# A change to a kernel

A Trainium2 kernel in raw Bass. Each change is traced through the code before it is run; then its result is given, and at the end why.

## The inputs

The reference program's inputs, by name, type and shape:

~~~text
x: float32 [16, 128, 128]
ctx_1024: float32 [16, 128, 128]
L0_xattn_Wq: float32 [128, 128]
L0_xattn_bq: float32 [128]
L0_xattn_Wk: float32 [128, 128]
L0_xattn_bk: float32 [128]
L0_xattn_Wv: float32 [128, 128]
L0_xattn_bv: float32 [128]
L0_xattn_Wo: float32 [128, 128]
L0_xattn_bo: float32 [128]
L0_ffn_router_w: float32 [128, 8]
L0_ffn_router_b: float32 [8]
L0_ffn_w1: float32 [8, 128, 1024]
L0_ffn_b1: float32 [8, 1024]
L0_ffn_w2: float32 [8, 512, 128]
L0_ffn_b2: float32 [8, 128]
~~~

## The kernel

This version passes the check below. Parts that the changes do not touch are left out, as marked.

~~~python
import concourse.bass as bass
from concourse import mybir
from contextlib import ExitStack
B = 16
S = 128
D = 128
HEADS = 16
HD = D // HEADS
E = 8
F = 512
PAIRS = B // 2
TOKENS = B * S
PAGES = TOKENS // S
TILES = PAGES + E - 1
PARTS = 3
SLOTS = 6
ROWS = SLOTS * HD
HALF = HEADS // 2
EPS = 1e-5
def xattn_ffn(nc, x, ctx_in, wq, wk, wv, wo, bq, bk, bv, bo, rw, rb, w1, b1, w2, b2, out):
    f32, bf16, f16 = mybir.dt.float32, mybir.dt.bfloat16, mybir.dt.float16
    i32, u32 = mybir.dt.int32, mybir.dt.uint32
    ALU = mybir.AluOpType
    ACT = mybir.ActivationFunctionType
    X = mybir.AxisListType.X
    qk_dram = nc.dram_tensor("qk_stacked", (B, 2, ROWS, 2, HALF * S), bf16).ap()
    rows_dram = nc.dram_tensor("token_rows", (TOKENS, 2 * D), f32).ap()
    with ExitStack() as stack:
        def sb(name, shape, dt=f32):
            return stack.enter_context(nc.sbuf_tensor(name, shape, dt))
        def sem(name):
            return stack.enter_context(nc.semaphore(name))
# ... lines 33 to 37 left out
        pick = sb("pick", [128, HALF, S], bf16)
        count = sb("count", [128, 128])
        expert_of = sb("expert_of", [128, 1])
        token_no = sb("token_no", [128, 2])
        eps = sb("eps", [128, 1])
        power = sb("power", [128, B])
        wq_sb, wk_sb, wv_sb, wo_sb = (sb(n, [128, 128]) for n in ("wq_sb", "wk_sb", "wv_sb", "wo_sb"))
        bq_sb, bk_sb, bv_sb = (sb(n, [128, 1]) for n in ("bq_sb", "bk_sb", "bv_sb"))
        bo_sb = sb("bo_sb", [128, D])
        rw_sb = sb("rw_sb", [128, E])
        rb_sb = sb("rb_sb", [128, E])
        w1_sb = sb("w1_sb", [128, E * 2 * F])
        b1_sb = sb("b1_sb", [128, E * 2 * F])
        w2_sb = sb("w2_sb", [128, E * F])
        b2_sb = sb("b2_sb", [128, E * D])
        x_all = sb("x_all", [128, B, D])
        ctx_all = sb("ctx_all", [128, B, D])
        v_all = sb("v_all", [128, B, D])
        xb_all = x_all
        bv_cols = sb("bv_cols", [128, 128])
        obias = sb("obias", [128, D])
        stats1 = sb("stats1", [128, B, 6])
        mv1 = sb("mv1", [128, B, 2])
        var1 = sb("var1", [128, B])
        rstd1 = sb("rstd1", [128, B])
        staged = [sb(f"staged{u}", [128, 4, D]) for u in range(2)]
        stagedT = [sb(f"stagedT{u}", [128, 4 * S]) for u in range(2)]
        qkf = [sb(f"qkf{u}", [128, 2, 2 * S]) for u in range(2)]
        resid = [sb(f"resid{u}", [128, 2, 2 * S]) for u in range(2)]
        parts = [sb(f"parts{u}", [128, 2 * SLOTS, 2 * S], bf16) for u in range(2)]
        qk = [sb(f"qk{u}", [128, 2, HALF, S], bf16) for u in range(2)]
        rowmax = [sb(f"rowmax{u}", [128, HEADS]) for u in range(2)]
        maxres = [sb(f"maxres{u}", [128, HEADS]) for u in range(2)]
        maxparts = [sb(f"maxparts{u}", [128, 2, 8, HALF], bf16) for u in range(2)]
        maxT = [sb(f"maxT{u}", [128, S], bf16) for u in range(2)]
# ... lines 73 to 111 left out
        up = [sb(f"up{u}", [128, F]) for u in range(2)]
        gate = [sb(f"gate{u}", [128, F]) for u in range(2)]
        sig = [sb(f"sig{u}", [128, F]) for u in range(2)]
        hid = [sb(f"hid{u}", [128, F]) for u in range(2)]
        hidT = [sb(f"hidT{u}", [128, F]) for u in range(2)]
        base = [sb(f"base{u}", [128, D]) for u in range(2)]
        final = [sb(f"final{u}", [128, D]) for u in range(2)]
        bank = [stack.enter_context(nc.psum_tensor(f"bank{n}", [128, 512], f32)) for n in range(8)]
        in_x, in_ctx, in_w, in_ffn = sem("in_x"), sem("in_ctx"), sem("in_w"), sem("in_ffn")
        consts = sem("consts")
        x_var, x_rstd = sem("x_var"), sem("x_rstd")
        obias_mm, bv_ready, obias_ready, xb_ready = sem("obias_mm"), sem("bv_ready"), sem("obias_ready"), sem("xb_ready")
        staged_ok, T_mm, T_ok = sem("staged_ok"), sem("T_mm"), sem("T_ok")
        P_mm, V_mm = sem("P_mm"), sem("V_mm")
        qkf_ok, high_ok, v_ok = sem("qkf_ok"), sem("high_ok"), sem("v_ok")
        resid_ok, parts_ok = sem("resid_ok"), sem("parts_ok")
        qk_out = [sem("qk_out0"), sem("qk_out1")]
        qk_in = [sem("qk_in0"), sem("qk_in1")]
        a_mm, max_ok, maxparts_ok, maxT_mm, maxT_ok = (
            sem(n) for n in ("a_mm", "max_ok", "maxparts_ok", "maxT_mm", "maxT_ok"))
        b_mm, probs_ok, vpad_ok, pv_mm, oT_ok, o_mm, att_ok, attT_mm, attT_ok, wo_mm = (
# ... lines 133 to 143 left out
        gotT_mm, gotT_ok, h_mm, gate_ok, up_ok, sig_ok, hid_ok, hidT_mm, hidT_ok, y_mm, base_ok, final_ok = (
            sem(n) for n in ("gotT_mm", "gotT_ok", "h_mm", "gate_ok", "up_ok", "sig_ok", "hid_ok",
                             "hidT_mm", "hidT_ok", "y_mm", "base_ok", "final_ok"))
        N_IN_W = 12
        N_IN_FFN = 4
        def wait(eng, s, value):
            if isinstance(value, int) and value <= 0:
                return
            eng.wait_ge(s, value)
        def run_front(ahead, step):
            def both(eng):
                ahead(0, 0)
                for u in range(2):
                    ahead(u + 1, 1 - u)
                    step(u, u, 0)
                with eng.Fori(1, PAIRS // 2 - 1) as i:
                    for u in range(2):
                        ahead(2 * i + u + 1, 1 - u)
                        step(2 * i + u, u, i)
                ahead(PAIRS - 1, 1)
                step(PAIRS - 2, 0, PAIRS // 2 - 1)
                step(PAIRS - 1, 1, PAIRS // 2 - 1)
            return both
        def run_slots(eng, slot_fn):
            def peeled(b):
                slot_fn(b, b // 2, b % 2, 0 <= b < B, b + 1 < B, 1 <= b <= B, 2 <= b <= B + 1)
            for b in range(-1, 4):
                peeled(b)
            with eng.Fori(2, PAIRS - 1) as p:
                for u in range(2):
                    slot_fn(2 * p + u, p, u, True, True, True, True)
            for b in range(B - 2, B + 2):
                peeled(b)
        def run_tiles(eng, step_fn):
            def peeled(j):
                step_fn(j, j // 2, j % 2, lambda k: 0 <= j + k < TILES)
            for j in range(4):
                peeled(j)
            with eng.Fori(2, (TILES - 3) // 2) as i:
                for u in range(2):
                    step_fn(2 * i + u, i, u, lambda k: True)
            for j in range(2 * ((TILES - 3) // 2), TILES + 2):
                peeled(j)
        block = stack.enter_context(nc.Block())
        @block.sync
        def _(sp):
            sp.dma_start(x_all[:, :, :], x.rearrange("b t d -> t b d")).then_inc(in_x, 16)
            sp.dma_start(ctx_all[:, :, :], ctx_in.rearrange("b t d -> t b d")).then_inc(in_ctx, 16)
            for dst, src in ((wq_sb, wq), (wk_sb, wk), (wv_sb, wv), (wo_sb, wo), (rw_sb, rw),
                             (bq_sb, bq), (bk_sb, bk), (bv_sb, bv)):
                sp.dma_start(dst[:, :], src).then_inc(in_w, 16)
            sp.dma_start(bo_sb[:, :], bo.partition_broadcast(128)).then_inc(in_w, 16)
            sp.dma_start(rb_sb[:, :], rb.partition_broadcast(128)).then_inc(in_w, 16)
            with sp.Fori(0, PAIRS // 2) as i:
                for u in range(2):
                    pair = 2 * i + u
                    sp.wait_ge(parts_ok, 2 * pair + 2)
                    for v in range(2):
                        dst = qk_dram[bass.ds(2 * pair + v, 1), :, :, :, :].rearrange(
                            "o q (r d) p (i t) -> (d p i) (o q r) t", r=SLOTS, t=S)
                        sp.dma_start(dst, parts[u][:, :, v * S:(v + 1) * S]).then_inc(qk_out[u], 16)
            def load_qk(b, u):
                for p in range(2):
                    src = qk_dram[bass.ds(b, 1), :, :, p, :].rearrange("o q k f -> k (o q) f")
                    dst = qk[u][64 * p:64 * p + ROWS, :, :, :].rearrange("k q i t -> k q (i t)")
                    sp.dma_start(dst, src).then_inc(qk_in[u], 16)
            for u in range(2):
                sp.wait_ge(qk_out[u], 32 * (PAIRS // 2))
            def slot_fn(b, p, u, now, nxt, prev, prev2):
                if nxt:
                    wait(sp, b_mm, 4 * b)
                    load_qk(b + 1, 1 - u)
                if prev2:
                    sp.wait_ge(x2n_ok, b - 1)
                    sp.dma_start(rows_dram[bass.ds((b - 2) * S, S), :],
                                 rows[u][:, :, :].rearrange("t a d -> t (a d)")).then_inc(rows_out[u], 16)
            run_slots(sp, slot_fn)
        @block.gpsimd
        def _(pool):
            g = nc.gpsimd
# ... lines 224 to 227 left out
            g.memset(power[:, :], -0.5)
            g.memset(eps[:, :], EPS)
            g.memset(seen[:, :], 0.0)
            for u in range(2):
                g.memset(maxparts[u][:, :, :, :], 0.0)
                g.memset(vpad[u][:, :, :], 0.0)
            pool.drain()
# ... lines 235 to 243 left out
                g.memset(vpad[u][:, :, HD:HD + 1], 1.0)
            pool.drain()
            g.tensor_copy(ident_bf[:, :], ident[:, :]).then_inc(consts, 1)
            pool.wait_ge(x_var, 1)
            g.tensor_scalar(var1[:, :], mv1[:, :, 1], EPS, None, ALU.add)
            pool.drain()
            g.tensor_tensor(rstd1[:, :], var1[:, :], power[:, :], ALU.pow).then_inc(x_rstd, 1)
            for p in range(2):
                for a in range(PARTS):
                    g.affine_select(out=pick[:, :, :], in_=pick[:, :, :], compare_op=ALU.not_equal,
# ... lines 254 to 263 left out
            with pool.Fori(0, PAIRS // 2) as i:
                for u in range(2):
                    pair = 2 * i + u
                    pool.wait_ge(high_ok, pair + 1)
                    g.tensor_tensor(resid[u][:, :, :], qkf[u][:, :, :], parts[u][:, 0::SLOTS, :],
                                    ALU.subtract).then_inc(resid_ok, 1)
            pool.wait_ge(obias_ready, 1)
            g.tensor_tensor(xb_all[:, :, :], x_all[:, :, :],
                            obias[:, :].unsqueeze(1).to_broadcast([128, B, D]), ALU.add).then_inc(xb_ready, 1)
            pool.wait_ge(v_ok, PAIRS)
            def slot_fn(b, p, u, now, nxt, prev, prev2):
                if nxt:
                    wait(pool, pv_mm, 4 * b)
                    g.tensor_copy(vpad[1 - u][:, :, 0:HD],
                                  v_all[:, bass.ds(b + 1, 1), :].rearrange("k o (h c) -> k (o h) c", h=HEADS)
                                  ).then_inc(vpad_ok, 1)
                if prev:
                    pool.wait_ge(x2_var, b)
                    g.tensor_tensor(var2[1 - u][:, :], mv2[1 - u][:, 1:2], eps[:, :], ALU.add)
                    pool.drain()
                    g.tensor_tensor(rstd2[1 - u][:, :], var2[1 - u][:, :], power[:, 0:1],
                                    ALU.pow).then_inc(x2_rstd, 1)
            run_slots(pool, slot_fn)
            pool.wait_ge(index_ok, 1)
            for u in range(2):
                pool.wait_ge(rows_out[u], 16 * PAIRS)
            def gather(j, u):
                g.tensor_copy(gather_at[u][:, :], from_row[:, bass.ds(j, 1)])
                pool.drain()
                g.indirect_dma_start(got[u][:, :], None, rows_dram[:, :],
                                     bass.IndirectOffsetOnAxis(gather_at[u][:, :], 0)).then_inc(gathered[u], 16)
            gather(0, 0)
            gather(1, 1)
            pool.wait_ge(in_ffn, 16 * N_IN_FFN)
            def step_fn(j, i, u, has):
                if has(0):
# ... lines 300 to 302 left out
                    g.tensor_tensor(base[u][:, :], got[u][:, 0:D], b2_sb[:, bass.ds(e * D, D)],
                                    ALU.add).then_inc(base_ok, 1)
                if has(2):
                    pool.wait_ge(gotT_mm, j + 1)
                    pool.wait_ge(base_ok, j + 1)
                    gather(j + 2, u)
                if has(-2):
                    wait(pool, scattered[u], 16 * (i - 1))
                    pool.wait_ge(final_ok, j - 1)
                    g.tensor_copy(scatter_at[u][:, :], to_row[:, bass.ds(j - 2, 1)])
                    pool.drain()
# ... lines 314 to 317 left out
            for u in range(2):
                pool.wait_ge(scattered[u], 16 * ((TILES - u + 1) // 2))
        @block.scalar
        def _(act):
            a = nc.scalar
            act.dma_start(w1_sb[:, :].rearrange("p (e f) -> p e f", e=E), w1.rearrange("e p f -> p e f")).then_inc(in_ffn, 16)
            act.dma_start(w2_sb[:, :].rearrange("p (g d) -> p g d", d=D), w2.rearrange("e (c p) d -> p (e c) d", p=128)).then_inc(in_ffn, 16)
            act.dma_start(b1_sb[:, :], b1.partition_broadcast(128)).then_inc(in_ffn, 16)
            act.dma_start(b2_sb[:, :], b2.partition_broadcast(128)).then_inc(in_ffn, 16)
            act.wait_ge(in_w, 160)
            def evac_T(pair, u):
                act.wait_ge(T_mm, pair + 1)
                wait(act, V_mm, pair - 1)
                a.copy(stagedT[u][:, :], bank[u][:, :]).then_inc(T_ok, 1)
            def evac_P(pair, u, half):
                act.wait_ge(P_mm, pair + 1)
                wait(act, resid_ok, pair - 1)
                a.activation(qkf[u][:, 0, :], bank[2 + u][:, 0:2 * S], ACT.Identity, bias=bq_sb[:, 0:1])
                a.activation(qkf[u][:, 1, :], bank[2 + u][:, 2 * S:4 * S], ACT.Identity,
                             bias=bk_sb[:, 0:1]).then_inc(qkf_ok, 1)
                act.wait_ge(qkf_ok, pair + 1)
                wait(act, qk_out[u], 32 * half)
                a.copy(parts[u][:, 0::SLOTS, :], qkf[u][:, :, :]).then_inc(high_ok, 1)
                act.wait_ge(V_mm, pair + 1)
                a.copy(v_all[:, bass.ds(2 * pair, 2), :].rearrange("k b d -> k (b d)"),
                       bank[4 + u][:, 0:2 * D]).then_inc(v_ok, 1)
            run_front(evac_T, evac_P)(act)
            def slot_fn(b, p, u, now, nxt, prev, prev2):
                if prev:
                    act.wait_ge(pv_mm, 4 * b)
                    wait(act, o_mm, b - 1)
                    a.copy(oT[:, :], bank[4][:, :]).then_inc(oT_ok, 1)
                def exps(f):
                    act.wait_ge(b_mm, 4 * b + f + 1)
                    wait(act, pv_mm, 4 * b + f - 3)
                    a.activation(probsT[f][:, :], bank[2 + f % 2][:, :], ACT.Exp,
                                 scale=float(HD) ** -0.5).then_inc(probs_ok, 1)
                if now:
                    exps(0)
                    exps(1)
                if prev2:
                    act.wait_ge(x2T_mm, b - 1)
                    wait(act, lg_mm, b - 2)
                    a.copy(x2T[:, :], bank[7][:, 0:S]).then_inc(x2T_ok, 1)
                if prev:
                    act.wait_ge(attT_mm, b)
                    wait(act, wo_mm, b - 1)
                    a.copy(attT[:, :], bank[6][:, 0:S]).then_inc(attT_ok, 1)
                if now:
                    exps(2)
                    exps(3)
                if nxt:
                    act.wait_ge(maxT_mm, b + 2)
                    a.copy(maxT[1 - u][:, :], bank[6][:, 0:S // 2].bitcast(bf16)).then_inc(maxT_ok, 1)
            run_slots(act, slot_fn)
            def step_fn(j, i, u, has):
                if has(1):
                    act.wait_ge(gotT_mm, j + 2)
                    wait(act, h_mm, j)
                    a.copy(gotT[1 - u][:, :], bank[6][:, 0:S]).then_inc(gotT_ok, 1)
                if has(0):
                    act.wait_ge(gate_ok, j + 1)
                    wait(act, hid_ok, j - 1)
                    a.activation(sig[u][:, :], gate[u][:, :], ACT.Sigmoid).then_inc(sig_ok, 1)
                if has(-1):
                    act.wait_ge(hidT_mm, j)
                    wait(act, y_mm, j - 2)
                    a.copy(hidT[1 - u][:, :], bank[5 - u][:, :]).then_inc(hidT_ok, 1)
            act.wait_ge(gotT_mm, 1)
            a.copy(gotT[0][:, :], bank[6][:, 0:S]).then_inc(gotT_ok, 1)
            run_tiles(act, step_fn)
        @block.vector
        def _(dve):
            v = nc.vector
            dve.wait_ge(in_x, 16)
            for b in range(B):
                v.bn_stats(stats1[:, b, :], x_all[:, b, :])
            dve.drain()
            for b in range(B):
                last = v.bn_aggr(mv1[:, b, :], stats1[:, b, :])
            last.then_inc(x_var, 1)
            dve.wait_ge(consts, 1)
            dve.wait_ge(in_w, 16 * 10)
            v.tensor_scalar(bv_cols[:, :], ones[:, :], bv_sb[:, 0:1], None, ALU.mult).then_inc(bv_ready, 1)
            dve.wait_ge(in_ctx, 16)
            dve.wait_ge(x_rstd, 1)
            def stage(pair, u):
                wait(dve, T_mm, pair - 1)
                for k in range(2):
                    b = bass.ds(2 * pair + k, 1)
                    v.tensor_scalar(staged[u][:, k, :], x_all[:, b, :].rearrange("t o d -> t (o d)"),
                                    mv1[:, b, 0:1].rearrange("t o d -> t (o d)"), rstd1[:, b],
                                    ALU.subtract, ALU.mult)
                v.tensor_copy(staged[u][:, 2:4, :], ctx_all[:, bass.ds(2 * pair, 2), :]).then_inc(staged_ok, 1)
            def split(pair, u, half):
                s = parts[u]
                dve.wait_ge(high_ok, pair + 1)
                dve.wait_ge(resid_ok, pair + 1)
                v.tensor_copy(s[:, 1::SLOTS, :], resid[u][:, :, :])
                v.tensor_copy(s[:, 3:5, :], s[:, 0:1, :].to_broadcast([128, 2, 2 * S]))
                v.tensor_copy(s[:, 8:12:3, :], s[:, 6:7, :].to_broadcast([128, 2, 2 * S]))
                dve.drain()
                v.tensor_tensor(s[:, 2:11:8, :], resid[u][:, :, :], s[:, 1::SLOTS, :], ALU.subtract
                                ).then_inc(parts_ok, 1)
                v.tensor_copy(s[:, 5:10:4, :], s[:, 1::SLOTS, :]).then_inc(parts_ok, 1)
            run_front(stage, split)(dve)
            dve.wait_ge(obias_mm, 1)
            v.tensor_tensor(obias[:, :], bank[6][:, 0:D], bo_sb[:, :], ALU.add).then_inc(obias_ready, 1)
            dve.wait_ge(xb_ready, 1)
            def slot_fn(b, p, u, now, nxt, prev, prev2):
                w = 1 - u
                if prev2:
                    dve.wait_ge(x2_rstd, b - 1)
                    v.tensor_scalar(rows[u][:, 1, :], rows[u][:, 0, :], mv2[u][:, 0:1], rstd2[u][:, 0:1],
                                    ALU.subtract, ALU.mult).then_inc(x2n_ok, 1)
                if prev:
                    dve.wait_ge(o_mm, b)
                    wait(dve, attT_mm, b - 1)
                    o = bank[5][:, :].rearrange("t (h c) -> t h c", c=32)
                    v.reciprocal(rsum[:, :], o[:, :, HD])
# ... lines 438 to 441 left out
                def maxes(f):
                    dve.wait_ge(a_mm, 4 * b + f + 5)
                    v.tensor_reduce(rowmax[w][:, 4 * f:4 * f + 4],
                                    bank[f % 2][:, :].rearrange("t (j k) -> t j k", j=4), X, ALU.max
                                    ).then_inc(max_ok, 1)
# ... lines 447 to 503 left out
                                    ).then_inc(routed, 1)
                if prev:
                    dve.wait_ge(wo_mm, b)
                    wait(dve, rows_out[w], 16 * (p - 1 + u))
                    v.tensor_tensor(rows[w][:, 0, :], bank[7][:, 0:D],
                                    xb_all[:, bass.ds(b - 1, 1), :].rearrange("t o d -> t (o d)"), ALU.add)
                    dve.drain()
                    v.bn_stats(stats2[:, :], rows[w][:, 0, :])
                    dve.drain()
                    v.bn_aggr(mv2[w][:, :], stats2[:, :]).then_inc(x2_var, 1)
            run_slots(dve, slot_fn)
            dve.wait_ge(table_mm, 1)
            v.tensor_copy(table[:, :], bank[0][:, 0:128])
            v.tensor_scalar(occ[:, :], bank[0][:, 0:1], 0.5, None, ALU.is_gt)
            v.tensor_scalar(occ_bf[:, :], bank[0][:, 0:1], 0.5, None, ALU.is_gt).then_inc(occ_ok, 1)
            dve.wait_ge(tileno_mm, 1)
            v.tensor_copy(tile_of[:, :], bank[1][:, 0:1])
# ... lines 521 to 532 left out
            def step_fn(j, i, u, has):
                if has(0):
                    e = dve.value_load(tile_expert[0:1, bass.ds(j, 1)], min_val=0, max_val=E - 1)
                    dve.wait_ge(h_mm, j + 1)
                    v.tensor_tensor(gate[u][:, :], bank[1 + 2 * u][:, :],
                                    b1_sb[:, bass.ds(e * (2 * F) + F, F)], ALU.add).then_inc(gate_ok, 1)
                    v.tensor_tensor(up[u][:, :], bank[2 * u][:, :],
                                    b1_sb[:, bass.ds(e * (2 * F), F)], ALU.add).then_inc(up_ok, 1)
                if has(-2):
                    dve.wait_ge(y_mm, j - 1)
                    dve.wait_ge(base_ok, j - 1)
                    wait(dve, scattered[u], 16 * (i - 1))
                    v.tensor_tensor(final[u][:, :], bank[7][:, 0:D], base[u][:, :], ALU.add).then_inc(final_ok, 1)
                if has(0):
                    dve.wait_ge(sig_ok, j + 1)
                    dve.wait_ge(up_ok, j + 1)
                    wait(dve, hidT_mm, j - 1)
                    v.tensor_tensor(hid[u][:, :], up[u][:, :], sig[u][:, :], ALU.mult).then_inc(hid_ok, 1)
            run_tiles(dve, step_fn)
        @block.tensor
        def _(pe):
            t = nc.tensor
            pe.wait_ge(consts, 1)
            pe.wait_ge(in_w, 160)
            def transposes(pair, u):
                pe.wait_ge(staged_ok, pair + 1)
                wait(pe, T_ok, pair - 1)
                for k in range(4):
                    last = t.transpose(bank[u][:, k * S:(k + 1) * S], staged[u][:, k, :], ident[:, :])
                last.then_inc(T_mm, 1)
            def project(pair, u, half):
                pe.wait_ge(T_ok, pair + 1)
                wait(pe, qkf_ok, pair - 1)
                t.matmul(bank[2 + u][:, 0:2 * S], wq_sb[:, :], stagedT[u][:, 0:2 * S], start=True, stop=True)
                t.matmul(bank[2 + u][:, 2 * S:4 * S], wk_sb[:, :], stagedT[u][:, 2 * S:4 * S],
                         start=True, stop=True).then_inc(P_mm, 1)
                wait(pe, v_ok, pair - 1)
                for k in range(2):
                    last = t.matmul(bank[4 + u][:, k * D:(k + 1) * D], stagedT[u][:, (2 + k) * S:(3 + k) * S],
                                    wv_sb[:, :], start=True, stop=True)
                last.then_inc(V_mm, 1)
            run_front(transposes, project)(pe)
            pe.wait_ge(bv_ready, 1)
            t.matmul(bank[6][:, 0:D], bv_cols[:, :], wo_sb[:, :], start=True, stop=True).then_inc(obias_mm, 1)
            pe.wait_ge(qkf_ok, PAIRS)
            pe.wait_ge(v_ok, PAIRS)
            pe.wait_ge(obias_ready, 1)
            pe.wait_ge(consts, 2)
            def slot_fn(b, p, u, now, nxt, prev, prev2):
                w = 1 - u
                def scores_for_max(f):
                    if f == 0:
                        pe.wait_ge(qk_in[w], 32 * (p + 1 + u))
                    wait(pe, max_ok, 4 * b + f + 3)
                    lo = 64 * (f // 2)
                    for j in range(4):
                        i = 4 * (f % 2) + j
                        last = t.matmul(bank[f % 2][:, j * S:(j + 1) * S], qk[w][lo:lo + ROWS, 0, i, :],
                                        qk[w][lo:lo + ROWS, 1, i, :], start=True, stop=True)
                    last.then_inc(a_mm, 1)
                def scores_T(f):
                    if f == 0:
                        pe.wait_ge(maxT_ok, b + 1)
                    wait(pe, probs_ok, 4 * b + f - 1)
                    lo = 64 * (f // 2)
                    for j in range(4):
                        i = 4 * (f % 2) + j
                        dst = bank[2 + f % 2][:, j * S:(j + 1) * S]
                        t.matmul(dst, qk[u][lo:lo + ROWS, 1, i, :], qk[u][lo:lo + ROWS, 0, i, :],
                                 start=True, stop=False)
                        last = t.matmul(dst, pick[lo:lo + ROWS, i, :], maxT[u][lo:lo + ROWS, :],
                                        start=False, stop=True)
                    last.then_inc(b_mm, 1)
                def times_v(f):
                    pe.wait_ge(probs_ok, 4 * b + f + 1)
                    if f == 0:
                        pe.wait_ge(vpad_ok, b + 1)
                    for j in range(4):
                        last = t.matmul(bank[4][32 * j:32 * j + 32, f * S:(f + 1) * S], vpad[u][:, 4 * f + j, :],
                                        probsT[f][:, j * S:(j + 1) * S], start=True, stop=True)
                    last.then_inc(pv_mm, 1)
                if now:
                    scores_T(0)
                if prev:
                    pe.wait_ge(oT_ok, b)
                    if u == 0:
                        wait(pe, rank_read, p - 1)
                    for f in range(4):
                        last = t.transpose(bank[5][:, f * S:(f + 1) * S], oT[:, f * S:(f + 1) * S], ident[:, :])
# ... lines 622 to 684 left out
            def tile_T(j, u, i):
                pe.wait_ge(gathered[u], 16 * (i + 1))
                t.transpose(bank[6][:, 0:S], got[u][:, D:2 * D], ident[:, :]).then_inc(gotT_mm, 1)
            tile_T(0, 0, 0)
            def step_fn(j, i, u, has):
# ... lines 690 to 699 left out
                if has(-2):
# ... lines 701 to 703 left out
                    for c in range(4):
                        last = t.matmul(bank[7][:, 0:D], hidT[u][:, c * 128:(c + 1) * 128],
                                        w2_sb[:, bass.ds(e2 * F + c * D, D)], start=(c == 0), stop=(c == 3))
                    last.then_inc(y_mm, 1)
                if has(-1):
                    pe.wait_ge(hid_ok, j)
                    for c in range(4):
                        last = t.transpose(bank[5 - u][:, c * 128:(c + 1) * 128],
                                           hid[1 - u][:, c * 128:(c + 1) * 128], ident[:, :])
                    last.then_inc(hidT_mm, 1)
            run_tiles(pe, step_fn)
def kernel(x, ctx_1024, L0_xattn_Wq, L0_xattn_bq, L0_xattn_Wk, L0_xattn_bk, L0_xattn_Wv, L0_xattn_bv,
# ... lines 716 to 720 left out
    order = np.arange(D).reshape(HEADS, HD).T.reshape(-1)
    arrays = {
        "x": x, "ctx": ctx_1024,
        "wq": np.asarray(L0_xattn_Wq)[order].T, "wk": np.asarray(L0_xattn_Wk)[order].T,
        "wv": np.asarray(L0_xattn_Wv).T, "wo": np.asarray(L0_xattn_Wo).T,
        "bq": np.asarray(L0_xattn_bq)[order].reshape(D, 1), "bk": np.asarray(L0_xattn_bk)[order].reshape(D, 1),
        "bv": np.asarray(L0_xattn_bv).reshape(D, 1), "bo": L0_xattn_bo,
        "rw": L0_ffn_router_w, "rb": L0_ffn_router_b,
        "w1": L0_ffn_w1, "b1": np.asarray(L0_ffn_b1).reshape(-1),
        "w2": L0_ffn_w2, "b2": np.asarray(L0_ffn_b2).reshape(-1),
    }
    arrays = {n: np.ascontiguousarray(a) for n, a in arrays.items()}
    nc = bacc.Bacc("TRN2", target_bir_lowering=False, num_devices=1)
    args = [nc.dram_tensor(n, a.shape, mybir.dt.from_np(a.dtype), kind="ExternalInput").ap()
            for n, a in arrays.items()]
    out = nc.dram_tensor("out", (TOKENS, D), mybir.dt.float32, kind="ExternalOutput").ap()
# ... lines 737 to 740 left out
~~~

## The check

Each version is built for the chip and then run in the instruction-level simulator with its race detector on. The run must end, and the outputs must be finite and agree with the reference within bounds. A version can fail by a data race, a semaphore race, a deadlock, NaN or inf, wrong values, a read of memory that it has not written, or a refusal by the build. The simulator fills memory that was never written with NaN and refuses most reads of bytes that still belong to an earlier tile. The race detector takes semaphore waits and drains, with what follows from them, as order. Queue order serves between TensorE's matmuls and transposes, except in the row-tile case below; on another engine it does not order a compute instruction's write after an earlier compute instruction's read, whatever the distance. It also counts as data races, when nothing orders them, two engines on one PSUM bank and 32-partition quadrant, reads included; two matmuls from different row tiles of one tiling mode into one bank and quadrant; and two Pool instructions in which different Q7 cores both read or both write the same 16 partitions, the cores being counted from each operand's start partition. A wait on an engine's compute instruction covers its earlier compute instructions. Most reads of SBUF or PSUM bytes last written under another tensor's name are refused, padding included.

## Change 1, to the kernel above

~~~diff
--- before.py
+++ after.py
@@ -12,18 +12,20 @@
 TOKENS = B * S
 PAGES = TOKENS // S
 TILES = PAGES + E - 1
+FIRST = 4
 PARTS = 3
 SLOTS = 6
 ROWS = SLOTS * HD
+DEPTH = 64
 HALF = HEADS // 2
 EPS = 1e-5
-def xattn_ffn(nc, x, ctx_in, wq, wk, wv, wo, bq, bk, bv, bo, rw, rb, w1, b1, w2, b2, out):
+def xattn_ffn(nc, x, ctx_in, columns, row_vectors, w1, b1, w2, b2, out):
     f32, bf16, f16 = mybir.dt.float32, mybir.dt.bfloat16, mybir.dt.float16
     i32, u32 = mybir.dt.int32, mybir.dt.uint32
     ALU = mybir.AluOpType
     ACT = mybir.ActivationFunctionType
     X = mybir.AxisListType.X
-    qk_dram = nc.dram_tensor("qk_stacked", (B, 2, ROWS, 2, HALF * S), bf16).ap()
+    qk_dram = nc.dram_tensor("qk_stacked", (PAIRS, 2, ROWS, 2, HALF, 2 * S), bf16).ap()
     rows_dram = nc.dram_tensor("token_rows", (TOKENS, 2 * D), f32).ap()
     with ExitStack() as stack:
         def sb(name, shape, dt=f32):
@@ -41,11 +43,12 @@
         token_no = sb("token_no", [128, 2])
         eps = sb("eps", [128, 1])
         power = sb("power", [128, B])
-        wq_sb, wk_sb, wv_sb, wo_sb = (sb(n, [128, 128]) for n in ("wq_sb", "wk_sb", "wv_sb", "wo_sb"))
-        bq_sb, bk_sb, bv_sb = (sb(n, [128, 1]) for n in ("bq_sb", "bk_sb", "bv_sb"))
-        bo_sb = sb("bo_sb", [128, D])
-        rw_sb = sb("rw_sb", [128, E])
-        rb_sb = sb("rb_sb", [128, E])
+        columns_sb = sb("columns_sb", [128, 4 * D + E + 3])
+        wq_sb, wk_sb, wv_sb, wo_sb = (columns_sb[:, k * D:(k + 1) * D] for k in range(4))
+        rw_sb = columns_sb[:, 4 * D:4 * D + E]
+        bq_sb, bk_sb, bv_sb = (columns_sb[:, 4 * D + E + k:4 * D + E + k + 1] for k in range(3))
+        row_vectors_sb = sb("row_vectors_sb", [128, D + E])
+        bo_sb, rb_sb = row_vectors_sb[:, 0:D], row_vectors_sb[:, D:D + E]
         w1_sb = sb("w1_sb", [128, E * 2 * F])
         b1_sb = sb("b1_sb", [128, E * 2 * F])
         w2_sb = sb("w2_sb", [128, E * F])
@@ -65,7 +68,7 @@
         qkf = [sb(f"qkf{u}", [128, 2, 2 * S]) for u in range(2)]
         resid = [sb(f"resid{u}", [128, 2, 2 * S]) for u in range(2)]
         parts = [sb(f"parts{u}", [128, 2 * SLOTS, 2 * S], bf16) for u in range(2)]
-        qk = [sb(f"qk{u}", [128, 2, HALF, S], bf16) for u in range(2)]
+        qk = [sb(f"qk{c}", [128, 2, HALF, 2 * S], bf16) for c in range(2)]
         rowmax = [sb(f"rowmax{u}", [128, HEADS]) for u in range(2)]
         maxres = [sb(f"maxres{u}", [128, HEADS]) for u in range(2)]
         maxparts = [sb(f"maxparts{u}", [128, 2, 8, HALF], bf16) for u in range(2)]
@@ -112,12 +115,12 @@
         up = [sb(f"up{u}", [128, F]) for u in range(2)]
         gate = [sb(f"gate{u}", [128, F]) for u in range(2)]
         sig = [sb(f"sig{u}", [128, F]) for u in range(2)]
-        hid = [sb(f"hid{u}", [128, F]) for u in range(2)]
-        hidT = [sb(f"hidT{u}", [128, F]) for u in range(2)]
+        hid, hidT = ([ctx_all[:, k + 4 * u:k + 4 * u + 4, :].rearrange("t b d -> t (b d)") for u in range(2)]
+                     for k in (0, 8))
         base = [sb(f"base{u}", [128, D]) for u in range(2)]
         final = [sb(f"final{u}", [128, D]) for u in range(2)]
         bank = [stack.enter_context(nc.psum_tensor(f"bank{n}", [128, 512], f32)) for n in range(8)]
-        in_x, in_ctx, in_w, in_ffn = sem("in_x"), sem("in_ctx"), sem("in_w"), sem("in_ffn")
+        in_x_first, in_x_rest, in_ctx, in_w, in_ffn = sem("in_x_first"), sem("in_x_rest"), sem("in_ctx"), sem("in_w"), sem("in_ffn")
         consts = sem("consts")
         x_var, x_rstd = sem("x_var"), sem("x_rstd")
         obias_mm, bv_ready, obias_ready, xb_ready = sem("obias_mm"), sem("bv_ready"), sem("obias_ready"), sem("xb_ready")
@@ -126,7 +129,7 @@
         qkf_ok, high_ok, v_ok = sem("qkf_ok"), sem("high_ok"), sem("v_ok")
         resid_ok, parts_ok = sem("resid_ok"), sem("parts_ok")
         qk_out = [sem("qk_out0"), sem("qk_out1")]
-        qk_in = [sem("qk_in0"), sem("qk_in1")]
+        qk_in = sem("qk_in")
         a_mm, max_ok, maxparts_ok, maxT_mm, maxT_ok = (
             sem(n) for n in ("a_mm", "max_ok", "maxparts_ok", "maxT_mm", "maxT_ok"))
         b_mm, probs_ok, vpad_ok, pv_mm, oT_ok, o_mm, att_ok, attT_mm, attT_ok, wo_mm = (
@@ -144,8 +147,7 @@
         gotT_mm, gotT_ok, h_mm, gate_ok, up_ok, sig_ok, hid_ok, hidT_mm, hidT_ok, y_mm, base_ok, final_ok = (
             sem(n) for n in ("gotT_mm", "gotT_ok", "h_mm", "gate_ok", "up_ok", "sig_ok", "hid_ok",
                              "hidT_mm", "hidT_ok", "y_mm", "base_ok", "final_ok"))
-        N_IN_W = 12
-        N_IN_FFN = 4
+        N_IN_FFN = 2 + 2 * E
         def wait(eng, s, value):
             if isinstance(value, int) and value <= 0:
                 return
@@ -166,13 +168,13 @@
             return both
         def run_slots(eng, slot_fn):
             def peeled(b):
-                slot_fn(b, b // 2, b % 2, 0 <= b < B, b + 1 < B, 1 <= b <= B, 2 <= b <= B + 1)
+                slot_fn(b, b // 2, b % 2, b // 2 % 2, 0 <= b < B, b + 1 < B, 1 <= b <= B, 2 <= b <= B + 1)
             for b in range(-1, 4):
                 peeled(b)
-            with eng.Fori(2, PAIRS - 1) as p:
-                for u in range(2):
-                    slot_fn(2 * p + u, p, u, True, True, True, True)
-            for b in range(B - 2, B + 2):
+            with eng.Fori(1, B // 4 - 1) as i:
+                for k in range(4):
+                    slot_fn(4 * i + k, 2 * i + k // 2, k % 2, k // 2, True, True, True, True)
+            for b in range(B - 4, B + 2):
                 peeled(b)
         def run_tiles(eng, step_fn):
             def peeled(j):
@@ -187,36 +189,41 @@
         block = stack.enter_context(nc.Block())
         @block.sync
         def _(sp):
-            sp.dma_start(x_all[:, :, :], x.rearrange("b t d -> t b d")).then_inc(in_x, 16)
-            sp.dma_start(ctx_all[:, :, :], ctx_in.rearrange("b t d -> t b d")).then_inc(in_ctx, 16)
-            for dst, src in ((wq_sb, wq), (wk_sb, wk), (wv_sb, wv), (wo_sb, wo), (rw_sb, rw),
-                             (bq_sb, bq), (bk_sb, bk), (bv_sb, bv)):
-                sp.dma_start(dst[:, :], src).then_inc(in_w, 16)
-            sp.dma_start(bo_sb[:, :], bo.partition_broadcast(128)).then_inc(in_w, 16)
-            sp.dma_start(rb_sb[:, :], rb.partition_broadcast(128)).then_inc(in_w, 16)
+            sp.dma_start(x_all[:, 0:FIRST, :], x[0:FIRST, :, :].rearrange("b t d -> t b d")).then_inc(in_x_first, 16)
+            sp.dma_start(x_all[:, FIRST:B, :], x[FIRST:B, :, :].rearrange("b t d -> t b d")).then_inc(in_x_rest, 16)
+            def write_parts(pair, u):
+                sp.wait_ge(parts_ok, 2 * pair + 2)
+                dst = qk_dram[bass.ds(pair, 1), :, :, :, :, :].rearrange(
+                    "o q (r d) p i t -> (d p i) (o q r) t", r=SLOTS)
+                sp.dma_start(dst, parts[u][:, :, :]).then_inc(qk_out[u], 16)
             with sp.Fori(0, PAIRS // 2) as i:
                 for u in range(2):
-                    pair = 2 * i + u
-                    sp.wait_ge(parts_ok, 2 * pair + 2)
-                    for v in range(2):
-                        dst = qk_dram[bass.ds(2 * pair + v, 1), :, :, :, :].rearrange(
-                            "o q (r d) p (i t) -> (d p i) (o q r) t", r=SLOTS, t=S)
-                        sp.dma_start(dst, parts[u][:, :, v * S:(v + 1) * S]).then_inc(qk_out[u], 16)
-            def load_qk(b, u):
-                for p in range(2):
-                    src = qk_dram[bass.ds(b, 1), :, :, p, :].rearrange("o q k f -> k (o q) f")
-                    dst = qk[u][64 * p:64 * p + ROWS, :, :, :].rearrange("k q i t -> k q (i t)")
-                    sp.dma_start(dst, src).then_inc(qk_in[u], 16)
+                    write_parts(2 * i + u, u)
+            def load_qk(pair, c):
+                for h in range(2):
+                    src = qk_dram[bass.ds(pair, 1), :, :, h, :, :].rearrange("o q k i t -> k (o q) (i t)")
+                    dst = qk[c][64 * h:64 * h + ROWS, :, :, :].rearrange("k q i t -> k q (i t)")
+                    sp.dma_start(dst, src).then_inc(qk_in, 16)
+            def load_expert(e):
+                sp.dma_start(w1_sb[:, bass.ds(e * (2 * F), 2 * F)],
+                             w1[bass.ds(e, 1), :, :].rearrange("o p f -> (o p) f")).then_inc(in_ffn, 16)
+                sp.dma_start(w2_sb[:, bass.ds(e * F, F)].rearrange("p (c d) -> p c d", d=D),
+                             w2[bass.ds(e, 1), :, :].rearrange("o (c p) d -> p (o c) d", p=128)
+                             ).then_inc(in_ffn, 16)
             for u in range(2):
-                sp.wait_ge(qk_out[u], 32 * (PAIRS // 2))
-            def slot_fn(b, p, u, now, nxt, prev, prev2):
-                if nxt:
+                sp.wait_ge(qk_out[u], 16 * (PAIRS // 2))
+            def slot_fn(b, p, u, c, now, nxt, prev, prev2):
+                if now and u == 0 and not (isinstance(p, int) and p == PAIRS - 1):
+                    sp.wait_ge(qk_in, 32 * (p + 1))
                     wait(sp, b_mm, 4 * b)
-                    load_qk(b + 1, 1 - u)
+                    load_qk(p + 1, 1 - c)
+                if now and u == 1:
+                    load_expert(p)
                 if prev2:
                     sp.wait_ge(x2n_ok, b - 1)
                     sp.dma_start(rows_dram[bass.ds((b - 2) * S, S), :],
                                  rows[u][:, :, :].rearrange("t a d -> t (a d)")).then_inc(rows_out[u], 16)
+            load_qk(0, 0)
             run_slots(sp, slot_fn)
         @block.gpsimd
         def _(pool):
@@ -228,6 +235,8 @@
             g.memset(power[:, :], -0.5)
             g.memset(eps[:, :], EPS)
             g.memset(seen[:, :], 0.0)
+            for c in range(2):
+                g.memset(qk[c][:, :, :, :], 0.0)
             for u in range(2):
                 g.memset(maxparts[u][:, :, :, :], 0.0)
                 g.memset(vpad[u][:, :, :], 0.0)
@@ -244,10 +253,11 @@
                 g.memset(vpad[u][:, :, HD:HD + 1], 1.0)
             pool.drain()
             g.tensor_copy(ident_bf[:, :], ident[:, :]).then_inc(consts, 1)
-            pool.wait_ge(x_var, 1)
-            g.tensor_scalar(var1[:, :], mv1[:, :, 1], EPS, None, ALU.add)
-            pool.drain()
-            g.tensor_tensor(rstd1[:, :], var1[:, :], power[:, :], ALU.pow).then_inc(x_rstd, 1)
+            for k, (lo, hi) in enumerate(((0, FIRST), (FIRST, B))):
+                pool.wait_ge(x_var, k + 1)
+                g.tensor_scalar(var1[:, lo:hi], mv1[:, lo:hi, 1], EPS, None, ALU.add)
+                pool.drain()
+                g.tensor_tensor(rstd1[:, lo:hi], var1[:, lo:hi], power[:, lo:hi], ALU.pow).then_inc(x_rstd, 1)
             for p in range(2):
                 for a in range(PARTS):
                     g.affine_select(out=pick[:, :, :], in_=pick[:, :, :], compare_op=ALU.not_equal,
@@ -268,15 +278,16 @@
                     g.tensor_tensor(resid[u][:, :, :], qkf[u][:, :, :], parts[u][:, 0::SLOTS, :],
                                     ALU.subtract).then_inc(resid_ok, 1)
             pool.wait_ge(obias_ready, 1)
-            g.tensor_tensor(xb_all[:, :, :], x_all[:, :, :],
-                            obias[:, :].unsqueeze(1).to_broadcast([128, B, D]), ALU.add).then_inc(xb_ready, 1)
             pool.wait_ge(v_ok, PAIRS)
-            def slot_fn(b, p, u, now, nxt, prev, prev2):
+            def slot_fn(b, p, u, c, now, nxt, prev, prev2):
                 if nxt:
                     wait(pool, pv_mm, 4 * b)
                     g.tensor_copy(vpad[1 - u][:, :, 0:HD],
                                   v_all[:, bass.ds(b + 1, 1), :].rearrange("k o (h c) -> k (o h) c", h=HEADS)
                                   ).then_inc(vpad_ok, 1)
+                if now:
+                    xb = xb_all[:, bass.ds(b, 1), :].rearrange("t o d -> t (o d)")
+                    g.tensor_tensor(xb, xb, obias[:, :], ALU.add).then_inc(xb_ready, 1)
                 if prev:
                     pool.wait_ge(x2_var, b)
                     g.tensor_tensor(var2[1 - u][:, :], mv2[1 - u][:, 1:2], eps[:, :], ALU.add)
@@ -320,11 +331,10 @@
         @block.scalar
         def _(act):
             a = nc.scalar
-            act.dma_start(w1_sb[:, :].rearrange("p (e f) -> p e f", e=E), w1.rearrange("e p f -> p e f")).then_inc(in_ffn, 16)
-            act.dma_start(w2_sb[:, :].rearrange("p (g d) -> p g d", d=D), w2.rearrange("e (c p) d -> p (e c) d", p=128)).then_inc(in_ffn, 16)
-            act.dma_start(b1_sb[:, :], b1.partition_broadcast(128)).then_inc(in_ffn, 16)
-            act.dma_start(b2_sb[:, :], b2.partition_broadcast(128)).then_inc(in_ffn, 16)
-            act.wait_ge(in_w, 160)
+            act.dma_start(columns_sb[:, :], columns).then_inc(in_w, 16)
+            act.dma_start(row_vectors_sb[:, :], row_vectors.partition_broadcast(128)).then_inc(in_w, 16)
+            act.dma_start(ctx_all[:, :, :], ctx_in.rearrange("b t d -> t b d")).then_inc(in_ctx, 16)
+            act.wait_ge(in_w, 32)
             def evac_T(pair, u):
                 act.wait_ge(T_mm, pair + 1)
                 wait(act, V_mm, pair - 1)
@@ -336,13 +346,15 @@
                 a.activation(qkf[u][:, 1, :], bank[2 + u][:, 2 * S:4 * S], ACT.Identity,
                              bias=bk_sb[:, 0:1]).then_inc(qkf_ok, 1)
                 act.wait_ge(qkf_ok, pair + 1)
-                wait(act, qk_out[u], 32 * half)
+                wait(act, qk_out[u], 16 * half)
                 a.copy(parts[u][:, 0::SLOTS, :], qkf[u][:, :, :]).then_inc(high_ok, 1)
                 act.wait_ge(V_mm, pair + 1)
                 a.copy(v_all[:, bass.ds(2 * pair, 2), :].rearrange("k b d -> k (b d)"),
                        bank[4 + u][:, 0:2 * D]).then_inc(v_ok, 1)
             run_front(evac_T, evac_P)(act)
-            def slot_fn(b, p, u, now, nxt, prev, prev2):
+            act.dma_start(b1_sb[:, :], b1.partition_broadcast(128)).then_inc(in_ffn, 16)
+            act.dma_start(b2_sb[:, :], b2.partition_broadcast(128)).then_inc(in_ffn, 16)
+            def slot_fn(b, p, u, c, now, nxt, prev, prev2):
                 if prev:
                     act.wait_ge(pv_mm, 4 * b)
                     wait(act, o_mm, b - 1)
@@ -389,20 +401,23 @@
         @block.vector
         def _(dve):
             v = nc.vector
-            dve.wait_ge(in_x, 16)
-            for b in range(B):
-                v.bn_stats(stats1[:, b, :], x_all[:, b, :])
-            dve.drain()
-            for b in range(B):
-                last = v.bn_aggr(mv1[:, b, :], stats1[:, b, :])
-            last.then_inc(x_var, 1)
+            for landed, batches in ((in_x_first, range(FIRST)), (in_x_rest, range(FIRST, B))):
+                dve.wait_ge(landed, 16)
+                for b in batches:
+                    v.bn_stats(stats1[:, b, :], x_all[:, b, :])
+                dve.drain()
+                for b in batches:
+                    last = v.bn_aggr(mv1[:, b, :], stats1[:, b, :])
+                last.then_inc(x_var, 1)
             dve.wait_ge(consts, 1)
-            dve.wait_ge(in_w, 16 * 10)
+            dve.wait_ge(in_w, 32)
             v.tensor_scalar(bv_cols[:, :], ones[:, :], bv_sb[:, 0:1], None, ALU.mult).then_inc(bv_ready, 1)
             dve.wait_ge(in_ctx, 16)
             dve.wait_ge(x_rstd, 1)
             def stage(pair, u):
                 wait(dve, T_mm, pair - 1)
+                if isinstance(pair, int) and 2 * pair == FIRST:
+                    dve.wait_ge(x_rstd, 2)
                 for k in range(2):
                     b = bass.ds(2 * pair + k, 1)
                     v.tensor_scalar(staged[u][:, k, :], x_all[:, b, :].rearrange("t o d -> t (o d)"),
@@ -423,8 +438,7 @@
             run_front(stage, split)(dve)
             dve.wait_ge(obias_mm, 1)
             v.tensor_tensor(obias[:, :], bank[6][:, 0:D], bo_sb[:, :], ALU.add).then_inc(obias_ready, 1)
-            dve.wait_ge(xb_ready, 1)
-            def slot_fn(b, p, u, now, nxt, prev, prev2):
+            def slot_fn(b, p, u, c, now, nxt, prev, prev2):
                 w = 1 - u
                 if prev2:
                     dve.wait_ge(x2_rstd, b - 1)
@@ -504,6 +518,7 @@
                                     ).then_inc(routed, 1)
                 if prev:
                     dve.wait_ge(wo_mm, b)
+                    dve.wait_ge(xb_ready, b)
                     wait(dve, rows_out[w], 16 * (p - 1 + u))
                     v.tensor_tensor(rows[w][:, 0, :], bank[7][:, 0:D],
                                     xb_all[:, bass.ds(b - 1, 1), :].rearrange("t o d -> t (o d)"), ALU.add)
@@ -553,7 +568,7 @@
         def _(pe):
             t = nc.tensor
             pe.wait_ge(consts, 1)
-            pe.wait_ge(in_w, 160)
+            pe.wait_ge(in_w, 32)
             def transposes(pair, u):
                 pe.wait_ge(staged_ok, pair + 1)
                 wait(pe, T_ok, pair - 1)
@@ -578,17 +593,19 @@
             pe.wait_ge(v_ok, PAIRS)
             pe.wait_ge(obias_ready, 1)
             pe.wait_ge(consts, 2)
-            def slot_fn(b, p, u, now, nxt, prev, prev2):
+            def slot_fn(b, p, u, c, now, nxt, prev, prev2):
                 w = 1 - u
+                this_qk = qk[c][:, :, :, u * S:(u + 1) * S]
+                next_qk = qk[c if u == 0 else 1 - c][:, :, :, w * S:(w + 1) * S]
                 def scores_for_max(f):
-                    if f == 0:
-                        pe.wait_ge(qk_in[w], 32 * (p + 1 + u))
+                    if f == 0 and u == 1:
+                        pe.wait_ge(qk_in, 32 * (p + 2))
                     wait(pe, max_ok, 4 * b + f + 3)
                     lo = 64 * (f // 2)
                     for j in range(4):
                         i = 4 * (f % 2) + j
-                        last = t.matmul(bank[f % 2][:, j * S:(j + 1) * S], qk[w][lo:lo + ROWS, 0, i, :],
-                                        qk[w][lo:lo + ROWS, 1, i, :], start=True, stop=True)
+                        last = t.matmul(bank[f % 2][:, j * S:(j + 1) * S], next_qk[lo:lo + DEPTH, 0, i, :],
+                                        next_qk[lo:lo + DEPTH, 1, i, :], start=True, stop=True)
                     last.then_inc(a_mm, 1)
                 def scores_T(f):
                     if f == 0:
@@ -598,9 +615,9 @@
                     for j in range(4):
                         i = 4 * (f % 2) + j
                         dst = bank[2 + f % 2][:, j * S:(j + 1) * S]
-                        t.matmul(dst, qk[u][lo:lo + ROWS, 1, i, :], qk[u][lo:lo + ROWS, 0, i, :],
+                        t.matmul(dst, this_qk[lo:lo + DEPTH, 1, i, :], this_qk[lo:lo + DEPTH, 0, i, :],
                                  start=True, stop=False)
-                        last = t.matmul(dst, pick[lo:lo + ROWS, i, :], maxT[u][lo:lo + ROWS, :],
+                        last = t.matmul(dst, pick[lo:lo + DEPTH, i, :], maxT[u][lo:lo + DEPTH, :],
                                         start=False, stop=True)
                     last.then_inc(b_mm, 1)
                 def times_v(f):
@@ -721,11 +738,11 @@
     order = np.arange(D).reshape(HEADS, HD).T.reshape(-1)
     arrays = {
         "x": x, "ctx": ctx_1024,
-        "wq": np.asarray(L0_xattn_Wq)[order].T, "wk": np.asarray(L0_xattn_Wk)[order].T,
-        "wv": np.asarray(L0_xattn_Wv).T, "wo": np.asarray(L0_xattn_Wo).T,
-        "bq": np.asarray(L0_xattn_bq)[order].reshape(D, 1), "bk": np.asarray(L0_xattn_bk)[order].reshape(D, 1),
-        "bv": np.asarray(L0_xattn_bv).reshape(D, 1), "bo": L0_xattn_bo,
-        "rw": L0_ffn_router_w, "rb": L0_ffn_router_b,
+        "columns": np.concatenate(
+            [np.asarray(L0_xattn_Wq)[order].T, np.asarray(L0_xattn_Wk)[order].T, np.asarray(L0_xattn_Wv).T,
+             np.asarray(L0_xattn_Wo).T, np.asarray(L0_ffn_router_w), np.asarray(L0_xattn_bq)[order, None],
+             np.asarray(L0_xattn_bk)[order, None], np.asarray(L0_xattn_bv)[:, None]], axis=1),
+        "row_vectors": np.concatenate([np.asarray(L0_xattn_bo), np.asarray(L0_ffn_router_b)]),
         "w1": L0_ffn_w1, "b1": np.asarray(L0_ffn_b1).reshape(-1),
         "w2": L0_ffn_w2, "b2": np.asarray(L0_ffn_b2).reshape(-1),
     }
~~~

### Trace

1. Hunks in order.
 - Constants `FIRST = 4` and `DEPTH = 64`; `qk_dram` becomes per pair, `(PAIRS, 2, ROWS, 2, HALF, 2 * S)`.
 - `columns_sb` and `row_vectors_sb` replace ten small weight tensors, whose names become views.
 - `qk` doubles to `[128, 2, HALF, 2 * S]`; `hid` and `hidT` become views of `ctx_all`.
 - `in_x` splits in two, `qk_in` becomes one semaphore, `N_IN_W` goes, `N_IN_FFN` becomes 18.
 - `run_slots` gains `c` and a four-slot loop body.
 - SP: x in two DMAs, one DMA per pair for `parts`, `load_qk` per pair, `load_expert` per odd slot.
 - Pool: memsets `qk`, computes `rstd1` in two halves, adds `obias` per slot.
 - ACT: issues weights and ctx first, b1 and b2 later; `qk_out` counts halve.
 - DVE: statistics in two halves, a `x_rstd` wait in `stage`, `xb_ready` waited per slot.
 - PE: contraction over 64 rows, pair-based `qk` views. Host: concatenated arrays.

2. Host and weights. Columns are 4*128+8+3 = 523 wide; the views put rw at 512..519 and bq, bk, bv at 520, 521, 522, the concatenation order. Argument order x, ctx, columns, row_vectors, w1, b1, w2, b2, out matches the signature. Two DMAs increment `in_w` to 32, and ACT, DVE and PE all wait for 32, the full count. Space: `qk` grows by 8192 bytes per partition and the four `hid`/`hidT` tensors give back 8192; the weights hold the same bytes. No growth worth a sum.

3. Loop indices. Peeled slots are -1..3, the loop `Fori(1, 3)` covers 4..11, and the peeled tail covers 12..17. In the loop at i=1, k=3: b=7, p=3, u=1, c=1, equal to b//2, b%2, p%2. Slot -1 gives p=-1, u=1, c=1. All five engines' `slot_fn` take `c`. Parts of kernel, slot_fn and step_fn are left out; nothing is assumed about them.

4. First half of x. DVE waits `in_x_first`, does bn_stats for 0..3, drains, aggregates, and increments `x_var` to 1; then 4..15 give 2. Pool waits `x_var, k + 1`, writes its slice of `var1`, drains, and raises `rstd1`. Does `stage` touch batch 4 before half two? `run_front` calls `ahead(u + 1, 1 - u)` with u=1, so pair is the int 2, and `2 * pair == FIRST` adds `dve.wait_ge(x_rstd, 2)`. Every later pair follows on DVE. `x_rstd` also carries the ordering of DVE's own `mv1` writes. Pool needs only DVE's opening work, so there is no cycle.

5. `parts` to DRAM. `"o q (r d) p i t -> (d p i) (o q r) t"`: d, p, i give 8*2*8 = 128 with strides 16*256, 8*256 and 256, which merge; q stride 48*4096 equals 6*(8*4096), so (q r) merges to 12. Source `parts[u]` is [128, 12, 256]. One increment of 16 per pair: ACT waits `16 * half`, 0 for the first and 48 for the last. The DMA for pair u+2 needs `parts_ok`, which needs `high_ok` after that wait, so one DMA at a time is in flight per semaphore. SP finally waits 64 = 16*4 on each before reading DRAM.

6. `load_qk`. Source is [48, 2, 2048], destination rows 64h..64h+47, the same. `load_qk(0, 0)` lifts `qk_in` to 32. Slot 0 waits 32 and loads pair 1 into qk[1]; slot 2 waits 64 and `b_mm` 8, then loads pair 2 into qk[0]. Readers of qk[0]: slots -1 and 0 in `scores_for_max`, slots 0 and 1 in `scores_T`. All precede the eighth `b_mm` on PE. Middle, slot 6: p=3, c=1, waits 128 and `b_mm` 24, loads pair 4 into qk[0], last read in slot 5. Last, slot 12 loads pair 7; slot 14 has int p=7 and skips.
 PE at slot -1 waits `32 * (p + 2)` = 32; at slot 1, 64; at slot 13, 256. At even slots the next batch is the other half of the pair already awaited, and `next_qk` picks qk[c]. Can increments of two loads mix on the one semaphore? The Trainium skill's DMA page warns of two DMAs sharing one; here SP waits for `32 * (p + 1)` before the next load, and every wait asks for both DMAs' full total, so no partial mixture can satisfy it.

7. Could SP stall PE? PE slot 2p-1 needs pair p, issued at SP slot 2p-2, which needs `b_mm` 4(2p-2), finished in PE slot 2p-3. The preceding rows store waits on `x2n_ok` for still older batches. No cycle.

8. Contraction of 64 rows. Who writes rows 48..63 of `qk`? `g.memset(qk[c][:, :, :, :], 0.0)`, ahead of a Pool drain and `consts`, which PE waits for. DMA overwrites of rows 0..47 follow through DVE's `consts` wait, `parts_ok` and SP. `maxT` is copied over all 128 partitions, and its source `maxparts` is zeroed in full. `pick` rows: the `affine_select` reads `pick[:, :, :]` whole, so in the passing kernel the full tile was already written. Start partitions 0 and 64 with 64 rows are legal. The two row tiles share a bank only at f and f+2, parted by `max_ok` or `probs_ok`.

9. `xb` per slot. Pool writes `x_all` batch b in slot b, after `obias_ready`, which covers all DVE reads in `stage`. DVE in slot b waits `xb_ready, b`, reached by Pool's slot b-1, and reads batch b-1; Pool may then be writing batch b, other bytes. At slot 16 the count is 16. Pool's slot b-1 waits only for `pv_mm` 4(b-1), PE work older than `wo_mm` b. What did the removed early `xb_ready` wait cover? Pool constants set after the first `consts` increment; `split` still waits `resid_ok`, issued by Pool after those. That gap is closed.

10. `hid`, `hidT` on `ctx_all`. Batches 0..3 and 4..7 for hid, 8..11 and 12..15 for hidT: disjoint. Is DVE's write of hid ordered after DVE's own ctx reads, which queue order would not provide? The copy increments `staged_ok`, PE waits for it, and DVE's `h_mm` wait returns from PE. ACT's hidT write waits `hidT_mm`, after the same chain. DMA of ctx is covered by `in_ctx`. The name is `ctx_all` throughout.

11. Experts. Odd slots 1..15 give p = 0..7, each expert once: 16 DMAs plus b1 and b2 is 18 = `N_IN_FFN`, and Pool waits 288. w2's (o c) has size-one o and merges. The waits of PE and DVE on `in_ffn` lie in lines left out.

12. Weighing. No printed line yields a race, a stall or an unwritten read. The riskiest access is the widened read of `qk` rows 48..63 with the reuse of qk[1 - c]; it is closed by the Pool memset before `consts` and by `wait(sp, b_mm, 4 * b)`. What remains is hidden waits on renamed counts. The forecast is a pass.

Verdict before the run: it passes the check (chance of passing: 86 in 100).

### Result

The version passed the check.

## Why change 1 passed

A near version failed with a semaphore race:

~~~text
SemaphoreRace: DVE (I-1405) waits for semaphore $100 in_x >= 16, which can be met by SP (I-52) (incremented it to 16) and also by SP (I-53) (incremented it to 32): on hardware the wait may pass after either.
~~~

From that version to this one:

~~~diff
--- before.py
+++ after.py
@@ -121,5 +121,5 @@
         final = [sb(f"final{u}", [128, D]) for u in range(2)]
         bank = [stack.enter_context(nc.psum_tensor(f"bank{n}", [128, 512], f32)) for n in range(8)]
-        in_x, in_ctx, in_w, in_ffn = sem("in_x"), sem("in_ctx"), sem("in_w"), sem("in_ffn")
+        in_x_first, in_x_rest, in_ctx, in_w, in_ffn = sem("in_x_first"), sem("in_x_rest"), sem("in_ctx"), sem("in_w"), sem("in_ffn")
         consts = sem("consts")
         x_var, x_rstd = sem("x_var"), sem("x_rstd")
@@ -190,6 +190,6 @@
         @block.sync
         def _(sp):
-            sp.dma_start(x_all[:, 0:FIRST, :], x[0:FIRST, :, :].rearrange("b t d -> t b d")).then_inc(in_x, 16)
-            sp.dma_start(x_all[:, FIRST:B, :], x[FIRST:B, :, :].rearrange("b t d -> t b d")).then_inc(in_x, 16)
+            sp.dma_start(x_all[:, 0:FIRST, :], x[0:FIRST, :, :].rearrange("b t d -> t b d")).then_inc(in_x_first, 16)
+            sp.dma_start(x_all[:, FIRST:B, :], x[FIRST:B, :, :].rearrange("b t d -> t b d")).then_inc(in_x_rest, 16)
             def write_parts(pair, u):
                 sp.wait_ge(parts_ok, 2 * pair + 2)
@@ -402,6 +402,6 @@
         def _(dve):
             v = nc.vector
-            for k, batches in enumerate((range(FIRST), range(FIRST, B))):
-                dve.wait_ge(in_x, 16 * (k + 1))
+            for landed, batches in ((in_x_first, range(FIRST)), (in_x_rest, range(FIRST, B))):
+                dve.wait_ge(landed, 16)
                 for b in batches:
                     v.bn_stats(stats1[:, b, :], x_all[:, b, :])
~~~

The place that could most easily have broken is the split load of `x`. The change issues two DMAs from SP, for batches 0..3 and 4..15, and DVE starts on the first part before the second has landed.

In the near version both DMAs increment one semaphore, `in_x`, and DVE waits for `16 * (k + 1)`. The message names that: DVE (I-1405) waits for `in_x >= 16`, which SP's I-52 or I-53 can meet. The two increments differ only by which DMA lands first, and nothing orders them.

The DMA page of the Trainium skill gives the same rule: a DMA runs on up to 16 engines that finish independently, completion is not first-in-first-out per issuing engine, and two DMAs in flight on one semaphore can fill each other's count. So 16 could be reached with part of batches 0..3 missing, and `bn_stats` would read it.

The passing version gives each DMA its own semaphore, `in_x_first` and `in_x_rest`, and `dve.wait_ge(landed, 16)` waits for one DMA's whole count before its batches are read.

Other shared counts stay sound by waiting for totals: `in_w` for 32, `qk_in` for `32 * (p + 1)` before the next load.

On a chip. No chip run of this version is shown, and a pass in the simulator leaves that open.

The trace in hindsight. The forecast was right. Step 4 takes the split of `x` but only says "DVE waits `in_x_first`, does bn_stats for 0..3"; it never asks why two semaphores are needed, and step 12 names the `qk` rows as riskiest instead. Step 6 does apply the shared-semaphore rule, to `qk_in`, and closes it correctly.

Steps 8 and 9 each leave something out, harmlessly. Step 8: "parted by `max_ok` or `probs_ok`" is true, but "The two row tiles share a bank only at f and f+2" is incomplete: `bank[f % 2]` and f running 0..3 also puts the next slot's f = 0, row 0, on the bank of f = 2, row 64; `max_ok` and `probs_ok` part that too. Step 9: "Pool's slot b-1 waits only for `pv_mm` 4(b-1)" leaves out `pool.wait_ge(x2_var, b)`: slot b-1 waits for `x2_var` b-1 after its add, and slot b-2 waits for `x2_var` b-2 before it; DVE raises that in its slot b-2, before its slot b waits for `xb_ready`, so there is still no cycle.

Step 8 on `pick` and `maxT` rests partly on left-out lines, and step 11's `in_ffn` waits on PE and DVE wholly; Pool's wait is printed. The pass settles both for the simulator only.

To carry over. When one load is split into two DMAs so that work can start on the first part, check that the early wait counts a semaphore only that DMA increments; a shared semaphore is sound only where every increment that the wait does not count is ordered after the wait or after the increments that it counts.
